# A change to a kernel

A Trainium2 kernel in Tile. Each change is traced through the code before it is run; then its result is given, and at the end why.

## The inputs

From the reference program:

~~~python
kernel_name = 'mk_conv_preact_d4_conv_nchw1024_54e504'
~~~

The reference program's inputs, by name, type and shape:

~~~text
x: float32 [1, 1024, 64, 64]
L0_conv_log_A: float32 [64]
L0_conv_dt_w: float32 [1, 64]
L0_conv_dt_b: float32 [1]
L0_conv_ln_w: float32 [64, 64]
L0_conv_ln_b: float32 [64, 64]
L1_conv_weight: float32 [1024, 1024]
L1_conv_bias: float32 [1024, 1]
L2_conv_in_proj_w: float32 [3072, 1024]
L2_conv_in_proj_b: float32 [3072]
L2_conv_dw_w: float32 [1024, 1, 3]
L2_conv_dw_b: float32 [1024]
L2_conv_dbc_w: float32 [34, 1024]
L2_conv_dbc_b: float32 [34]
L2_conv_A_log: float32 [2, 8]
L2_conv_Dparam: float32 [2]
L2_conv_mobius: float32 [2, 4]
L2_conv_out_proj_w: float32 [1024, 1024]
L2_conv_out_proj_b: float32 [1024]
L3_conv_weight: float32 [1024, 1024]
L3_conv_bias: float32 [1024, 1]
~~~

## The kernel

This version passes the check below. Parts that the changes do not touch are left out, as marked.

~~~python
from contextlib import ExitStack
import numpy as np
import concourse.bass as bass
import concourse.tile as tile
from concourse import mybir
from concourse._compat import with_exitstack
# ... lines 7 to 12 stand in the diff
PSUM = bass.MemoryType.PSUM
DRAM = bass.MemoryType.DRAM
P = 128
C = 1024
HW = 64
N = HW * HW
CT = C // P
NB = 8
FB = N // NB
TPB = FB // P
NT = N // P
R = FB // HW
HEADS, S, DH = 2, 8, 512
NF = 1 + 2 * S
OI = 3 * C // P
FAR = 1e30
# ... lines 29 to 38 stand in the diff
KH = CT // 2
OG = 2
NG = KH // OG
NP = NB // 2
QB = FB // 2
QO = OG * P
SIDES = {"P1": (0, "b11"), "P2": (1, "b21"), "P6": (4, "t2"), "P7": (5, "t3"), "P5": (3, "t1"),
         "P4": (2, "t4"), "P3": (6, "b22")}
ORDER_A = ["P1", "P2", "P6", "P7", "P5", "P4", "P3"]
ORDER_B = ["P1", "P3", "P2", "P6", "P7", "P5", "P4"]
ORDER_C = ["P1", "P3", "P2", "P5", "P6", "P7", "P4"]
ORDER_D = ["P1", "P5", "P2", "P6", "P7", "P4", "P3"]
HN = N // 2
T0 = HN // P
TR = HW // 2
TW = HW // T0
CH = 2
NPIECE = T0 // 4
_PAR = [("b1", CT), ("bin", OI), ("dww", 3 * CT), ("dwb", CT), ("bout", CT), ("b3", CT),
# ... lines 58 to 64 stand in the diff
    for name, n in spec:
        out[name] = slice(at, at + n)
        at += n
    return out, at
PAR, NPAR = _columns(_PAR)
CST, NCST = _columns(_CST)
@with_exitstack
def tile_net(ctx: ExitStack, tc: tile.TileContext, x, par_d, cst_d, w_d, w2_d, dbcw_d, out):
    nc = tc.nc
    const = ctx.enter_context(tc.tile_pool(name="const", bufs=1))
    psum = ctx.enter_context(tc.tile_pool(name="psum", bufs=2, space=PSUM))
    gemm = [None]
    def ps_tp(name):
        return psum.tile([P, FB], F32, tag="tp", name=name)
    dram = ctx.enter_context(tc.tile_pool(name="dram", bufs=1, space=DRAM))
    def ps_tile(tag, bufs, name):
        pool = psum if tag == "tp" else phase[0]
        return pool.tile([P, FB], F32, tag=tag, bufs=bufs, name=name)
    x0_d, x1_d, x2_d = (dram.tile([C, N], F32, name=f"x{i}_d") for i in range(3))
    s_d = [[[dram.tile([P, KH * OG * P], F32, name=f"s{m}_{g}_{i}_d") for i in range(4)]
            for g in range(NG)] for m in range(NW)]
    s2_d = {m: dram.tile([7, 7, P, 2 * QO], F32, name=f"s2_{m}_d") for m in (WG, WO, W3)}
    res_d = dram.tile([C, N], F32, name="res_d")
    tok_d = dram.tile([HEADS * N + NSPEC, DH + NF2], F32, name="tok_d")
    y_d = dram.tile([HEADS * N + P * NK, DH], F32, name="y_d")
    perm_d = dram.tile([HEADS * N, 1], I32, name="perm_d")
    cst = const.tile([P, NCST], F32, name="cst")
    nc.sync.dma_start(cst, cst_d)
    par = const.tile([P, NPAR], F32, name="par")
    nc.sync.dma_start(par, par_d)
    ident = cst[:, CST["ident"]]
    def pcol(name, i, rows=P):
        at = PAR[name].start + i
        return par[:rows, at : at + 1]
    X = [None] * NB
    places = [2, 3, 0, 1]
    def load(nb, d):
        at = places.pop(0)
        places.append(at)
        X[nb] = image[:, :, at * FB : (at + 1) * FB]
        nc.sync.dma_start(X[nb], d[:, nb * FB : (nb + 1) * FB].rearrange("(ct p) n -> p ct n", p=P))
    def save(nb, d):
        nc.scalar.dma_start(d[:, nb * FB : (nb + 1) * FB].rearrange("(ct p) n -> p ct n", p=P), X[nb])
# ... lines 108 to 124 left out
    def rsqrt(v, n, name, rows=P):
        r = small.tile([P, CT], F32, tag="rs_r", name=f"{name}_r")[:rows, :n]
        t = small.tile([P, CT], F32, tag="rs_t", name=f"{name}_t")[:rows, :n]
        nc.scalar.activation(r, v, AF.Ln)
        nc.scalar.activation(r, r, AF.Exp, scale=-0.5)
# ... lines 130 to 134 left out
    def moments(name, tiles, some=None, mv=None):
# ... lines 136 to 144 left out
    def norm_steps(name, mean, var, n=CT, layernorm=False, finer=False):
# ... lines 146 to 148 left out
        nc.tensor.matmul(pg[:, :n], cst[:, CST["group"]], mean, start=True, stop=True)
        yield
        d = tile_("d")
        nc.vector.tensor_tensor(d, mean, pg[:, :n], ALU.subtract)
        nc.vector.tensor_tensor(d, d, d, ALU.mult)
        nc.vector.tensor_tensor(d, d, var, ALU.add)
        if finer:
            yield
        pv = ps_tp(f"{name}_pv")
        nc.tensor.matmul(pv[:, :n], cst[:, CST["group"]], d, start=True, stop=True)
        yield
        v, bias = tile_("v"), tile_("bias")
        if layernorm:
            nc.vector.scalar_tensor_tensor(v, pv[:, :n], 1e-5, var, ALU.mult, ALU.add)
            nc.vector.tensor_scalar(v, v, 1e-10, None, ALU.add)
            centre = mean
        else:
            nc.vector.tensor_scalar(v, pv[:, :n], 1e-5, None, ALU.add)
            centre = pg[:, :n]
        scale = yield from rsqrt(v, n, f"{name}_r")
        nc.vector.scalar_tensor_tensor(bias, centre, -1.0, scale, ALU.mult, ALU.mult)
        return scale, bias
    src = const.tile([P, NK], I32, name="src")
    dst_ = const.tile([P, NK], I32, name="dst")
    nc.vector.tensor_copy(src, cst[:, CST["from"]].to_broadcast([P, NK]))
    nc.vector.tensor_copy(dst_, cst[:, CST["to"]])
    diag = const.tile([P, LC], F32, name="diag")
# ... lines 176 to 183 stand in the diff
    lines = [sorts.tile([HEADS * NT, 2, P], F32, name=f"lines{i}") for i in range(2)]
    turned_ = [sorts.tile([P, 2, HEADS * NT], F32, name=f"turned{i}") for i in range(2)]
    swap = [sorts.tile([P, 2, P // 2], F32, name=f"swap{i}") for i in range(2)]
    order_i = sorts.tile([HEADS * NT, P], I32, name="order_i")
    nc.gpsimd.iota(order_i, pattern=[[1, P]], base=0, channel_multiplier=P)
    def make_scores():
        gx, gy = cst[:, CST["gx"]], cst[:, CST["gy"]]
        m4 = par[:, PAR["mob"]].rearrange("p (h i) -> p h i", h=HEADS)
        det = small.tile([P, 2, HEADS], F32, tag="mb_det", name="mb_det")
        for i in range(2):
            nc.vector.tensor_tensor(det[:, i], m4[:, :, i], m4[:, :, 3 - i], ALU.mult)
        dd = small.tile([P, HEADS], F32, tag="mb_d", name="mb_d")
        nc.vector.tensor_tensor(dd, det[:, 0], det[:, 1], ALU.subtract)
        nc.vector.scalar_tensor_tensor(dd, dd, -1.0, dd, ALU.mult, ALU.max)
        nc.vector.tensor_scalar(dd, dd, 0.001, None, ALU.max)
        rs = yield from rsqrt(dd, HEADS, "mb")
        ms = small.tile([P, HEADS, 4], F32, tag="mb_ms", name="mb_ms")
        nc.vector.tensor_tensor(ms, m4, rs.unsqueeze(2).to_broadcast([P, HEADS, 4]), ALU.mult)
        def t(name):
            return small.tile([P, HEADS, NT], F32, tag=f"mb_{name}", name=f"mb_{name}", bufs=1)
        def tt(out, a, b, op):
            nc.vector.tensor_tensor(out, a, b, op)
        def m(i):
            return ms[:, :, i : i + 1].to_broadcast([P, HEADS, NT])
        gx, gy = (g.unsqueeze(1).to_broadcast([P, HEADS, NT]) for g in (gx, gy))
# ... lines 209 to 247 left out
        tt(wi, wi, q, ALU.subtract)
# ... lines 249 to 256 left out
        nc.tensor.transpose(pt[: HEADS * NT, :P], wr.rearrange("p h b -> p (h b)"), ident)
        nc.vector.tensor_copy(lines[0][:, 0], pt[: HEADS * NT, :P])
        nc.vector.tensor_copy(lines[0][:, 1], order_i)
    def sort_work():
        eng, bits = nc.vector, 7
        flip = cst[: HEADS * NT, CST["flip"]]
        def compare(t, new, bit):
# ... lines 264 to 266 left out
            rows, _, w = t.shape
# ... lines 268 to 270 left out
            over = swap[0][:rows, :, : w // 2]
            same = swap[1][:rows, 0, : w // 2]
            step = swap[1][:rows, 1, : w // 2]
# ... lines 274 to 281 left out
            eng.tensor_tensor(like(step), ib, ia, ALU.subtract)
# ... lines 283 to 285 left out
            eng.tensor_tensor(ib2, ib, like(step), ALU.subtract)
        def negate(v):
            eng.tensor_scalar(v, v, -1.0, None, ALU.mult)
        def turn_over(t, new):
            rows, _, w = t.shape
            yield "turn"
            pt = ps_tp("sort")
            for c in range(2):
                nc.tensor.transpose(pt[:w, c * rows : (c + 1) * rows], t[:, c], ident[:rows, :rows])
            yield "take"
            nc.scalar.copy(new.rearrange("p c w -> p (c w)"), pt[:w, : 2 * rows])
        now, other = lines
        negate(now.rearrange("p c (u s l) -> p (c u) s l", s=2, l=2)[:, :, 1])
        for k in range(1, 13):
            if k > bits:
                t, t2 = turned_
                yield from turn_over(now, t)
# ... lines 303 to 306 left out
                yield from turn_over(t, now)
# ... lines 308 to 315 left out
            elif k + 1 == bits:
# ... lines 317 to 319 left out
            elif k < 12:
# ... lines 321 to 326 left out
        for h in range(HEADS):
            r0, full = h * LC + S, (NK - 1) * LT
            perm = perm_d[h * N : (h + 1) * N]
            for idx in (src, dst_):
                nc.gpsimd.dma_start(idx[r0 : r0 + LT, : NK - 1],
                                  perm[:full].rearrange("(k r) o -> r (k o)", r=LT))
                nc.gpsimd.dma_start(idx[r0 : r0 + N - full, NK - 1 :], perm[full:])
# ... lines 334 to 348 left out
    def sum_weights(m, pool, dma, parts=2, lag=(0, 0)):
        half = KH * OG * P // parts
        for g, at in ((g, slice(i * half, (i + 1) * half)) for g in range(NG) for i in range(parts)):
# ... lines 352 to 357 left out
            yield from pause(1 + lag[0])
            s3 = t("s3")
            nc.gpsimd.tensor_tensor(s3, a[0], a[2], ALU.subtract)
            nc.gpsimd.tensor_tensor(a[2], a[2], a[3], ALU.add)
            nc.gpsimd.tensor_tensor(a[0], a[2], a[0], ALU.subtract)
            nc.gpsimd.tensor_tensor(a[1], a[1], a[0], ALU.subtract)
            yield from pause(1 + lag[1], True)
# ... lines 365 to 367 left out
    def sum_weights2(m, pool, dma, width=P, lag=(0, 0)):
        eng = nc.gpsimd
        def sub(out, a, b):
            eng.tensor_tensor(out, a, b, ALU.subtract)
        for c in range(2 * QO // width):
            at = slice(c * width, (c + 1) * width)
            w = pool.tile([P, 7, 4, width], F32, tag="s2", name=f"s2_{m}_{c}", bufs=1)
            for i, block in ((0, 0), (1, 1), (2, 3), (5, 2)):
                dma.dma_start(w[:, i], w2_d[m - NW, 4 * block : 4 * block + 4, :, at].rearrange("j p e -> p j e"))
            yield from pause(1 + lag[0])
# ... lines 378 to 381 left out
            if lag[1] is not None:
                yield from pause(1 + lag[1], True)
# ... lines 384 to 392 left out
            if lag[1] is not None:
                yield from pause(1 + lag[1], True)
# ... lines 395 to 400 left out
    with tc.issue_after(exp_ln.ins), tc.tile_pool(name="l0x", bufs=2) as lx, \
            tc.tile_pool(name="l0x2", bufs=1) as lx2, \
            tc.tile_pool(name="wsum0", bufs=1, side="right") as wsum0, \
            tc.tile_pool(name="l0", bufs=2) as l0, tc.tile_pool(name="ps0", bufs=2, space=PSUM) as ps0, \
# ... lines 405 to 424 left out
        negA = const.tile([P, S], F32, name="negA")
# ... lines 426 to 428 left out
        for t in range(T0):
            nc.gpsimd.tensor_scalar(dtm[:, t, :], cst[:, CST["row"]], pcol("dtw", t), None, ALU.mult)
# ... lines 431 to 434 left out
        def unit_stats(u, some):
            c, h = divmod(u, 2)
            for j in some:
                k, i = divmod(j, 4)
                nc.vector.bn_stats(stats[:, c * CH + k, 4 * h + i, :], half(u)[:, k, i * FB : (i + 1) * FB])
        norms = {}
        def norm_chunk(c):
# ... lines 442 to 445 left out
            norms[c] = yield from norm_steps(f"gn0_{c}", mean, var, CH, layernorm=True)
        xn, XT, PD, A, dt, PB = {}, {}, {}, {}, {}, {}
        def normalize(n):
            u, j = divmod(n, 4)
            q, k = divmod(j, CH)
            scale, bias = norms[u // 2]
            xn[n] = l0.tile([P, 2, TR, HW // 4], F32, tag=f"xn{k}", name=f"xn{n}")
            part = half(u)[:, k, :].rearrange("p (r a g w) -> p a g r w", r=TR, a=2, g=2)[:, q]
            nc.scalar.activation(xn[n], part, AF.Identity, bias=bias[:, k : k + 1], scale=scale[:, k : k + 1])
# ... lines 455 to 457 left out
        def turn_in(i, share, tag="tp"):
            u, g = divmod(i, NPIECE)
            XT[i] = l0.tile([P, 4, CH * P], F32, tag="xt", name=f"xt{i}", bufs=10)
            for b in range(2):
                pt = (psum if tag == "tp" else ps0).tile([P, FB], F32, tag=tag, name=f"xpt{i}_{b}")
                for j in range(2):
                    t = 4 * g + 2 * b + j
                    for k in range(CH):
                        nc.tensor.transpose(pt[:, (CH * j + k) * P : (CH * j + k + 1) * P],
                                            tile_in(u, t, k), ident)
                for j in range(2):
                    at = (u % 2) * T0 + 4 * g + 2 * b + j
                    to, ps = XT[i][:, 2 * b + j, :], pt[:, j * CH * P : (j + 1) * CH * P]
                    if 2 * b + j in share:
                        nc.vector.tensor_scalar(to, ps, pcol("lnw", at), pcol("lnb", at), ALU.mult, ALU.add)
                    else:
                        nc.scalar.activation(to, ps, AF.Identity, bias=pcol("lnb", at), scale=pcol("lnw", at))
        def row_dt(i):
            u, g = divmod(i, NPIECE)
            if g == 0:
                PD[u] = ps0.tile([P, FB], F32, tag="pd", name=f"pd{u}")
# ... lines 479 to 481 left out
        def decay(u, step):
            if step == 0:
# ... lines 484 to 488 left out
                nc.scalar.activation(e, e, AF.Exp, scale=-1.0)
                nc.scalar.activation(m, v, AF.Relu, bias=pcol("dtb", 0))
                nc.scalar.activation(e, e, AF.Ln, bias=1.0)
            elif step == 1:
                e, m = dt[u]
                nc.vector.tensor_tensor(m, m, e, ALU.add)
            else:
                A[u] = ps0.tile([P, FB], F32, tag="a", name=f"a{u}")
                nc.scalar.activation(A[u][:, : CH * P], dt[u][1], AF.Exp, scale=negA0[:, u % 2 : u % 2 + 1])
# ... lines 498 to 510 left out
        def turn_back(i):
            PB[i] = []
            for k in range(CH):
                pb = ps0.tile([P, FB], F32, tag="pb", name=f"pb{i}_{k}")
                for j in range(4):
                    nc.tensor.transpose(pb[:, j * P : (j + 1) * P], XT[i][:, j, k * P : (k + 1) * P], ident)
# ... lines 517 to 526 left out
        def squares(u, j, g=None):
# ... lines 528 to 533 left out
            else:
                part = half(u)[:, k, :].rearrange("p (r w) -> p r w", r=TR)[:, :, 16 * g : 16 * g + 16]
                at = h * NPIECE + g
                junk = junk[:, :FB].rearrange("p (r w) -> p r w", r=TR)
# ... lines 538 to 557 left out
        for _ in scores:
            pass
# ... lines 560 to 625 left out
        for _ in sums:
            pass
# ... lines 628 to 634 left out
        nc.vector.tensor_scalar_mul(mean1, mean1, 1.0 / N)
        nc.vector.tensor_tensor(off, mean1, mean0, ALU.subtract)
        nc.vector.tensor_tensor(off, off, off, ALU.mult)
        nc.vector.tensor_reduce(var1, sq0, AX.X, ALU.add)
        nc.vector.scalar_tensor_tensor(var1, var1, 1.0 / N, off, ALU.mult, ALU.subtract)
    for nb in range(NB // 2, NB):
        X[nb] = image[:, :, (nb - NB // 2) * FB : (nb - NB // 2 + 1) * FB]
    one_step = ExitStack()
    wpool = one_step.enter_context(tc.tile_pool(name="wts", bufs=5, reuse_waits="tile"))
# ... lines 644 to 646 left out
    def b_tile(name, k, pair):
        return bpool.tile([P, FB], F32, tag=name, name=f"{name}_{pair}_{k}")
    def b_sets(B, make, quick=False, eng=None):
        def plain(name, row, col, upto=KH):
            B.setdefault(name, [])
            for k in range(len(B[name]), upto):
# ... lines 653 to 655 left out
        def comb(name, one, two, ks, eng):
            if name not in B:
                B[name] = [b_tile(name, k, B["name"]) for k in range(KH)]
            for k in ks:
                eng.tensor_tensor(B[name][k], B[one][k], B[two][k], ALU.subtract)
# ... lines 661 to 667 left out
        for upto in (2, KH):
            plain("t1", 0, 1, upto)
            comb("t1", "t1", "b11", range(upto - 2, upto), nc.vector)
# ... lines 671 to 683 left out
    def multiply(m, B, put, add, fine=False, begun=False):
        for g in range(NG):
            one, two = ("A", "B") if turn_[0] == 0 else ("B", "A")
            turn_[0] ^= 1
            def banks(tag, what):
                return [gemm[-1].tile([P, FB], F32, tag=tag, name=f"mm{what}_{m}_{B['name']}_{g}_{i}")
                        for i in range(OG)]
            def some(to, w, name, fresh, o, ks=range(KH)):
                for k in ks:
                    nc.tensor.matmul(to[o], w[:, k, o * P : (o + 1) * P], B[name][k],
                                     start=(fresh and k == 0), stop=(k == KH - 1), skip_group_check=True)
            def product(to, i, name, fresh):
                w = weights(m, g, i)
                for o in range(OG):
                    some(to, w, name, fresh, o)
# ... lines 699 to 704 left out
            if begun and g == 0:
                a = banks(one, 1)
                wb, wa = weights(m, g, 1), weights(m, g, 0)
                for to, w, name, o, then in ((b, wb, "b21", 0, None), (b, wb, "b21", 1, True),
                                             (a, wa, "b11", 0, True), (a, wa, "b11", 1, "rest")):
                    some(to, w, name, True, o, range(2))
                    if then:
                        yield then
                for to, w, name, fn in ((b, wb, "b21", put), (a, wa, "b11", add)):
                    for o in range(OG):
                        some(to, w, name, True, o, range(2, KH))
                    out(fn, 0, 0, to)
                    yield
            else:
                yield from product(b, 1, "b21", True)
# ... lines 720 to 722 left out
                yield from product(a, 0, "b11", True)
# ... lines 724 to 726 left out
            yield from product(b, 6, "b22", True)
            out(put, 0, 1, b)
            yield
            yield from product(a, 4, "t2", False)
# ... lines 731 to 733 left out
            yield from product(b, 5, "t3", True)
            out(put, 1, 1, b)
            yield
            yield from product(a, 3, "t1", False)
# ... lines 738 to 740 left out
            yield from product(b, 2, "t4", False)
# ... lines 742 to 744 left out
    def run(pairs, mats, make, put, add, before=None, after=None, last_eng=None, fine=False, tell=False, B=None, begun=None, quick=False):
        def sets(i):
            B = begun if begun and i == 0 else {"name": f"{mats[0]}_{pairs[i]}"}
            def steps():
                if before is not None:
                    before(pairs[i])
                yield from b_sets(B, lambda t, ct, col: make(t, ct, 2 * pairs[i] + col), quick=quick or i == 0,
# ... lines 752 to 759 left out
        for i, pair in enumerate(pairs):
# ... lines 761 to 780 left out
    def normed(norm):
        def make(t, ct, nb):
            scale, bias = norm[ct]
            nc.scalar.activation(t, X[nb][:, ct, :], AF.Identity, bias=bias, scale=scale)
        return make
    def pointwise(name, m, bias_name, order, src, dst):
# ... lines 787 to 802 left out
        yield from run(order, [m], normed(norm), put, add, before, after, quick=True)
# ... lines 804 to 806 left out
        for pair in pairs:
# ... lines 808 to 816 left out
    with tc.manual_schedule(engines={E_.DVE, E_.PE, E_.Pool, E_.Activation}):
        for i, _ in enumerate(pointwise("l1", W1, "b1", [3, 2] + EARLY, x0_d, x1_d)):
# ... lines 819 to 822 left out
            elif last - 6 < i < last - 1:
                next(chain)
            elif i == last - 1:
# ... lines 826 to 832 left out
        for _ in sums:
            pass
    sum_pool.__exit__(None, None, None)
    def before2(pair):
        for nb in (2 * pair, 2 * pair + 1):
            if X[nb] is None:
                load(nb, x1_d)
    rg_pool = tc.tile_pool(name="l2r", bufs=4)
    rg_pools = [rg_pool.__enter__()]
    part, silus = {}, []
    def put2b(m, o, nb, ps):
        at = rg_pools.pop(0)
        rg_pools.append(at)
        part[o, nb] = at.tile([P, FB], F32, tag="rg", name=f"rg{o}_{nb}")
        nc.scalar.copy(part[o, nb], ps)
    def add2b(m, o, nb, ps):
        r = part.pop((o, nb))
        nc.vector.tensor_tensor(r, ps, r, ALU.add)
        silus.append((o, nb, r))
    def activate(n, dma=nc.sync):
        for o, nb, r in silus[:n]:
            nc.scalar.activation(r, r, AF.Silu, bias=pcol("bin", CT + o))
        for o, nb, r in silus[:n]:
            dma.dma_start(res_d[o * P : (o + 1) * P, nb * FB : (nb + 1) * FB], r)
        del silus[:n]
    with tc.tile_pool(name="l2a", bufs=2) as pa, tc.tile_pool(name="l2a2", bufs=1) as pa2, \
# ... lines 859 to 865 stand in the diff
        dbcb = par[:, PAR["dbcb"]]
        def tok_rows(t0, q, n, c0, h):
            return tok_d[h * N + t0 : h * N + t0 + q * P, c0 : c0 + n].rearrange("(q p) c -> p q c", p=P)
        def conv(o, nb):
            side = nb % 2
            xo = xs[o]
            n = f"{o}_{nb}"
            cv = psa.tile([P, FB], F32, tag="cv", name=f"cvp{n}", bufs=2)
            if side == 1:
                nc.vector.tensor_copy(carry[:, o, :], xo[:, 2 * FB :])
            at = side * FB
            nc.scalar.activation(cv, xo[:, at : at + FB], AF.Identity, bias=pcol("dwb", o),
                                 scale=pcol("dww", 3 * o))
            for t in (1, 2):
                nc.vector.scalar_tensor_tensor(cv, xo[:, at + t : at + t + FB], pcol("dww", 3 * o + t), cv,
                                               ALU.mult, ALU.add)
            if nb == NB - 1:
                e = end[:, o : o + 1]
                nc.vector.tensor_scalar(e, xo[:, 2 * FB : 2 * FB + 1], pcol("dww", 3 * o), pcol("dwb", o),
                                        ALU.mult, ALU.add)
                nc.vector.scalar_tensor_tensor(e, xo[:, 2 * FB + 1 :], pcol("dww", 3 * o + 1), e,
                                               ALU.mult, ALU.add)
            return o, nb, cv
        def turn(o, nb, cv):
            pair, side = divmod(nb, 2)
            h, c0 = o // KH, (o % KH) * P
            t0 = nb * FB - 1
            n = f"{o}_{nb}"
            xt = pa.tile([P, TPB, NV], F32, tag="xt", name=f"l2xt{n}", bufs=3)
# ... lines 895 to 900 left out
            if pair not in accs:
                accs[pair] = pa.tile([P, 2 * TPB + 1, HEADS * NF], F32, tag="acc", name=f"acc{pair}", bufs=2)
            acc = accs[pair][:, side * TPB : (side + 1) * TPB, :]
            old = acc if nb in done else dbcb.unsqueeze(1).to_broadcast([P, TPB, HEADS * NF])
# ... lines 905 to 907 left out
            if nb == 0:
                nc.sync.dma_start(tok_d[h * N : h * N + P - 1, c0 : c0 + P], xt[1:, 0, :])
                nc.sync.dma_start(tok_rows(t0 + P, TPB - 1, P, c0, h), xt[:, 1:, :])
            else:
                nc.sync.dma_start(tok_rows(t0, TPB, P, c0, h), xt)
        def put2a(m, o, nb, ps):
            pair, side = divmod(nb, 2)
            if side == 0:
                xs[o] = pa.tile([P, 2 + 2 * FB], F32, tag="xs", name=f"xs{o}_{pair}", bufs=4)
# ... lines 917 to 920 left out
            nc.scalar.copy(xs[o][:, 2 + side * FB : 2 + (side + 1) * FB], ps)
        CONVS = 2
        have, ready, due, due2, due3, made = set(), [], [], [], [], []
        def add2a(m, o, nb, ps):
            pair, side = divmod(nb, 2)
            part = xs[o][:, 2 + side * FB : 2 + (side + 1) * FB]
# ... lines 927 to 933 left out
            elif (o, nb - 1) in have:
                ready.append((o, nb))
        def follow():
            for c in due3:
                turn(*c)
# ... lines 939 to 943 left out
        def follow_on():
            for o, nb, ps in made:
                cv = pa.tile([P, FB], F32, tag="cv", name=f"cv{o}_{nb}", bufs=4)
# ... lines 947 to 949 left out
        def finish(pair):
            n = 2 * TPB
            yield
            acc = accs[pair].rearrange("p b (h f) -> p b h f", h=HEADS)
            if pair == NP - 1:
# ... lines 955 to 957 left out
                nc.tensor.transpose(pe[:CT, :P], end, ident)
                et = pa.tile([CT, P], F32, name="end_t", bufs=1)
                nc.scalar.copy(et, pe[:CT, :P])
                for h in range(HEADS):
                    nc.sync.dma_start(tok_d[h * N + N - 1 : h * N + N, :DH].rearrange("a (b c) -> (a b) c", c=P),
                                      et[h * KH : (h + 1) * KH, :])
                pz = ps_tp("end_dbc")
                for o in range(CT):
                    nc.tensor.matmul(pz[:1, : HEADS * NF], end[:, o : o + 1], both[:, o, P:], start=(o == 0), stop=(o == CT - 1))
                nc.vector.tensor_tensor(accs[pair][:1, n], pz[:1, : HEADS * NF], dbcb[:1], ALU.add)
                n += 1
            def t(name):
                w = pa.tile([P, 2 * TPB + 1, HEADS], F32, tag=f"sp_{name}", name=f"sp_{name}{pair}", bufs=1)
                return w[:, :n]
            f = acc[:, :n]
            v, m, e, u, d = t("v"), t("m"), t("e"), t("u"), t("d")
            nc.vector.tensor_copy(v, f[:, :, :, 0])
            nc.vector.tensor_scalar(m, v, 0.0, None, ALU.max)
            nc.scalar.activation(e, v, AF.Abs)
            nc.scalar.activation(e, e, AF.Exp, scale=-1.0)
            nc.vector.tensor_scalar(u, e, 1.0, None, ALU.add)
            nc.vector.tensor_scalar(d, u, -1.0, None, ALU.add)
            nc.vector.tensor_tensor(d, e, d, ALU.subtract)
            nc.vector.reciprocal(v, u)
            nc.vector.tensor_tensor(d, d, v, ALU.mult)
# ... lines 983 to 1002 stand in the diff
            nc.gpsimd.tensor_copy(both[:, :, :P], ident.unsqueeze(1).to_broadcast([P, CT, P]))
            nc.gpsimd.memset(row, 0.0)
            ends, i, chain = iter(()), -1, None
            for half in run(EARLY + LATE, [WX], normed(norm2), put2a, add2a, before2,
                            last_eng=nc.vector, fine=True, tell=True, begun=begun):
                if len(norm2) < CT:
                    n = len(SECOND)
                    if chain is None:
                        moments("gn2b", SECOND, range(2, 4), mv2)
                        chain = norm_steps("gn2b", mv2[:, 0, :n], mv2[:, 1, :n], n, finer=True)
                        turns = 0
                    turns += 1
                    if turns < 3:
                        next(chain), next(chain)
                    else:
                        columns(SECOND, finish_of(chain), norm2)
                if half:
                    if coming[0] == "take":
                        sort_on(True, 0)
                    if due3:
                        turn(*due3.pop(0))
                elif half is False:
                    turned = bool(due3)
                    follow()
                    follow_on()
                if half is not None:
                    continue
                i += 1
                if i > 14 and i % 14 == 4:
                    ends = finish(i // 14 - 1)
                next(ends, None)
                if coming[0] != "turn" or not turned:
                    sort_on(True, (0, 0, 0, 1, 3, 1, 0, 2, 0, 2, 3, 3, 0, 0)[i % 14])
            while coming[0] is not None:
                sort_on(True, 1)
            forget(EARLY)
            units = run([3, 2] + EARLY, [WR], normed(norm2), put2b, add2b, before2, fine=True, B=last_B[0])
            total, first, given = NP * 2 * NG * 7, 13, 0
            def next_units(upto):
                nonlocal given
                if given < upto:
                    given += 1
                    next(units, None)
            while ready or due or due2 or due3:
                follow()
                next_units(8)
                next_units(8)
                follow_on()
# ... lines 1051 to 1067 stand in the diff
            rows[k] = g = pgat.tile([P, DH + NF2], F32, tag="g", name=f"g{k}")
            nc.gpsimd.indirect_dma_start(
                out=g[:, :], out_offset=None, in_=tok_d[:, :],
                in_offset=bass.IndirectOffsetOnAxis(ap=src[:, k : k + 1], axis=0),
# ... lines 1072 to 1087 stand in the diff
            nc.vector.scalar_tensor_tensor(D, R, cj, cst[:, CST["far"]], ALU.subtract, ALU.max)
# ... lines 1089 to 1096 stand in the diff
            nc.tensor.matmul(pg, bts, cd.rearrange("p s t -> p (s t)"), start=True, stop=True)
            return pg
        def weigh(k, pg):
            E = decay_.pop(k)
            Ef = E.rearrange("p s t -> p (s t)")
            nc.vector.tensor_tensor(Ef, Ef, pg, ALU.mult)
            K = pg[:, :LC]
            nc.vector.tensor_reduce(K, E.rearrange("p s t -> p t s"), AX.X, ALU.add)
            for h in range(HEADS):
                at = slice(h * LC, (h + 1) * LC)
                nc.vector.tensor_tensor(G2[k % 2][at, at], K[at], diag[at], ALU.add)
        def apply(k):
            py = psb.tile([P, FB], F32, tag="y", name=f"py{k}")
            nc.tensor.matmul(py, G2[k % 2], rows.pop(k)[:, :DH], start=True, stop=True)
            if k + 1 < NK:
                for h in range(HEADS):
                    nc.scalar.copy(rows[k + 1][h * LC : h * LC + S, :DH], py[h * LC : h * LC + S])
            y = pb.tile([P, DH], F32, tag="y", name=f"y{k}")
            nc.scalar.copy(y, py)
            return y
        def scatter(k, y):
            nc.gpsimd.indirect_dma_start(
                out=y_d[:, :], out_offset=bass.IndirectOffsetOnAxis(ap=dst_[:, k : k + 1], axis=0),
                in_=y[:, :], in_offset=None,
            )
        sums = (None for m in (WO, W3) for _ in sum_weights2(m, ph, nc.sync, 64, lag=(1, None)))
        pgs = {}
        with tc.manual_schedule(engines={E_.DVE, E_.PE, E_.Pool, E_.Activation}):
            while given < first:
                next_units(total)
# ... lines 1127 to 1129 left out
            for k in range(-1, NK + 1):
                upto = first + (k + 2) * (total - first) // (NK + 2)
                turned = turn_rows(k + 1) if k + 1 < NK else None
# ... lines 1133 to 1136 left out
                if k + 2 < NK:
                    step_sums(k + 2)
                next_units(upto)
                y = apply(k - 1) if k > 0 else None
                if 0 <= k < NK:
                    pgs[k] = cross(k)
                if k + 1 < NK:
# ... lines 1144 to 1146 left out
                if 4 < k + 5 < NK:
                    gather(k + 5)
                next_units(upto)
# ... lines 1150 to 1153 left out
            while given < total:
                next_units(total)
# ... lines 1156 to 1158 left out
            for _ in sums:
                pass
# ... lines 1161 to 1170 left out
    def two_steps(jobs, norm2):
# ... lines 1172 to 1176 left out
        at = {}
        held = {}
# ... lines 1179 to 1182 left out
        def tile_of(j, name):
            if (j, name) not in held:
                held[j, name] = bq.tile([P, KH, FB], F32, tag="b", name=f"q{name}_{jobs[j][1]}_{jobs[j][2]}")
# ... lines 1186 to 1188 left out
        def rows_of(d, row, nb, k0=0, n=KH):
            r0 = (row * KH + k0) * P
            return d[r0 : r0 + n * P, nb * FB : (nb + 1) * FB].rearrange("(k p) n -> p k n", p=P)
        def fetch(d, pair, row, col, key):
            held[key] = t = xq.tile([P, KH, FB], F32, tag="x", name="x" + "_".join(map(str, key)))
            (nc.scalar if key[0] else nc.sync).dma_start(t, rows_of(d, row, 2 * pair + col))
        def less(eng, to, a, b):
            eng.tensor_tensor(to, a, b, ALU.subtract)
        def fill(j, name, row, col, k):
            scale, bias = (norm3 if kinds[j] == "last" else norm2)[row * KH + k]
            nc.scalar.activation(tile_of(j, name)[:, k], held[j, "x", name][:, k], AF.Identity,
                                 bias=bias, scale=scale)
        def comb(j, to, a, b, k):
            less(nc.vector, tile_of(j, to)[:, k], tile_of(j, a)[:, k], tile_of(j, b)[:, k])
# ... lines 1203 to 1211 left out
        def gate(j, name, row, col, k, step):
# ... lines 1213 to 1217 left out
            elif step == 1:
                pt = ps_tp(f"ypt{pair}_{name}{k}")
                for q in range(TPB):
                    nc.tensor.transpose(pt[:, q * P : (q + 1) * P],
                                        held[j, "y", name][:, q, k * P : (k + 1) * P], ident)
# ... lines 1223 to 1225 left out
        def load_y(j, name, row, col):
            held[j, "y", name] = t = yq.tile([P, TPB, DH], F32, tag="y", name=f"yq{jobs[j][2]}_{name}")
            nb = 2 * jobs[j][2] + col
            nc.scalar.dma_start(t, y_d[row * N + nb * FB : row * N + (nb + 1) * FB, :].rearrange(
# ... lines 1230 to 1246 left out
        def plan(j):
# ... lines 1248 to 1274 left out
            for (slot, to, a, b), kk in zip(late, ks):
                for i, k in enumerate(kk):
                    on(slot + i, comb, j, to, a, b, k)
            def alias(to, old):
                held[j, to] = tile_of(j, old)
# ... lines 1280 to 1286 left out
            def add_in(eng, to, a, row, col):
                x, y = piece(tile_of(j, to), row, col), piece(tile_of(j, a), row, col)
                eng.tensor_tensor(x, x, y, ALU.add)
            q0 = 7 * max(order.index("P5"), order.index("P7") if order is ORDER_D else 0)
            for row, col, slot in ((0, 0, 3), (1, 1, 9), (1, 0, 11), (0, 1, 13)) if order is ORDER_C else ():
                on(q0 + slot, add_in, nc.gpsimd, "D", "Q", row, col)
                for to in "DQ":
                    on(q0 + 7 + slot, add_in, nc.gpsimd, to, "Z", row, col)
            for row, col, slot, both in ((0, 0, 3, False), (1, 1, 8, False), (1, 0, 10, True),
# ... lines 1296 to 1298 left out
                if kind == "out":
                    on(q0 + slot + (1 if both else 2), add_in, nc.gpsimd, "D", "Z", row, col)
            top = "D" if kind == "out" else "Z"
# ... lines 1302 to 1317 left out
            if kind == "last":
                c0 = 7 if order is ORDER_D else 0
                done = (("C", 0, 0, {0: c0 + 20, 1: c0 + 22, 2: c0 + 24, 3: c0 + 26}), ("Q", 1, 1, {2: 41, 3: 43, 0: 45, 1: 47}),
                        ("V", 1, 0, {2: 48, 3: 49, 0: 50, 1: 52}), ("Z", 0, 1, {2: 53, 3: 54, 0: 55, 1: 56}))
            elif final:
                done = (("C", 0, 0, {0: 27, 1: 28, 2: 29, 3: 30}), ("Q", 1, 1, {2: 51, 3: 52, 0: 53, 1: 54}),
                        ("D", 0, 1, {2: 41, 3: 42, 0: 43, 1: 44}), ("V", 1, 0, {2: 53, 3: 54, 0: 55, 1: 56}))
            else:
                done = (("C", 0, 0, {0: 27, 1: 29, 2: 31, 3: 33}), ("Q", 1, 1, {2: 47, 3: 49, 0: 51, 1: 53}),
                        ("D", 0, 1, {2: 48, 3: 50, 0: 52, 1: 54}), ("V", 1, 0, {2: 55, 3: 57, 0: 59, 1: 61}))
            for name, row, col, when in done:
                nb = 2 * pair + col
                if quick:
                    first = {"C": 8 + c0, "Q": 30, "V": 37, "Z": 48}[name] if kind == "last" else min(when.values()) - 12
                    on(first, fetch, src_d, pair, row, col, (j, "x", name))
                for k, slot in when.items():
# ... lines 1334 to 1345 left out
                    if kind == "last":
                        on(slot + (0 if final else 2), lambda name=name, nb=nb, k=k, o=o: (
                            nc.sync if final else nc.scalar).dma_start(
                                out[o * P : (o + 1) * P, nb * FB : (nb + 1) * FB], tile_of(j, name)[:, k]))
# ... lines 1350 to 1366 left out
        def emit(j, outer, kind, row, col, ps):
            fresh = {"P1": "Z", "P5": "Q"}
            if jobs[j][0] == "out":
                fresh["P3"] = "D"
            if outer in fresh:
                to = piece(tile_of(j, fresh[outer]), row, col)
                if kind == "put":
                    nc.scalar.copy(to, ps)
                else:
                    nc.vector.tensor_tensor(to, ps, to, ALU.add)
            elif kind == "put" and outer in ("P2", "P7"):
                to = piece(tile_of(j, "C" if outer == "P2" else "V"), row, col)
                nc.vector.tensor_tensor(to, ps, piece(tile_of(j, "Z"), row, col), ALU.add)
            else:
                to = piece(tile_of(j, {"P2": "C", "P6": "Z", "P7": "V", "P4": "V", "P3": "Z"}[outer]), row, col)
                nc.vector.tensor_tensor(to, ps, to, ALU.add)
            if outer == "P7" and orders[j] is ORDER_C:
                to = piece(tile_of(j, "Q"), row, col)
                nc.vector.tensor_tensor(to, ps, to, ALU.add)
# ... lines 1386 to 1413 left out
        for slot in range(min(at), max(max(at), end + 6) + 1):
# ... lines 1415 to 1418 left out
                j, s = divmod(step, 7)
                outer = orders[j][s]
                product(j, outer, ("P1", "P5", "P2", "P4", "P6", "P3", "P7")[i])
            for f in at.get(slot, ()):
                f()
    with tc.manual_schedule(engines={E_.DVE, E_.PE, E_.Pool, E_.Activation}):
        two_steps([job for pair in range(NP) for job in (("gate", WG, pair), ("out", WO, pair))]
                  + [("last", W3, pair) for pair in range(NP)], norm2)
def _side():
    i = np.arange(HW)
    r = np.float64(np.float32(1) / np.float32(HW - 1))
    t = (i * r).astype(np.float32)
    a = (1 - t.astype(np.float64)).astype(np.float32)
    lin = (i * r - a.astype(np.float64)).astype(np.float32)
    lin[-1] = 1
    return lin
def _constants():
    c = np.zeros((P, NCST), np.float32)
    p, j = np.arange(P)[:, None], np.arange(P)[None, :]
    c[:, CST["ident"]] = p == j
    h, r = np.divmod(p, LC)
    t = np.arange(LC)[None, :]
    c[:, CST["fold"]] = r == t
    c[:, CST["same"]] = h == j // LC
    c[:, CST["upto"]] = (t < S) | (r <= t)
# ... lines 1444 to 1452 stand in the diff
    c[:, CST["row"]] = p // TW == j // TW
    s = 1 - 2 * ((np.arange(P)[:, None] >> np.arange(6)[None, :]) & 1)
    s[:, 5] = 1
    c[:, CST["flip"]] = np.concatenate([s[:, :1], -s[:, :1], s[:, :5] * s[:, 1:]], axis=1)
    lin = _side()
    c[:, CST["gx"]] = np.tile(lin, HW).reshape(NT, P).T
    c[:, CST["gy"]] = np.repeat(lin, HW).reshape(NT, P).T
    return c
_OUT = (1, C, HW, HW)
def kernel(**inputs):
    import concourse.bacc as _bacc
    from concourse.bass_utils import run_bass_kernel_spmd as _run
    g = {k: np.asarray(v) for k, v in inputs.items()}
    def cols(a):
        return a.reshape(-1, P).T
    def rows(a):
        return np.broadcast_to(a.reshape(1, -1), (P, a.size))
    par = np.zeros((P, NPAR), np.float32)
    par[:, PAR["b1"]] = cols(g["L1_conv_bias"])
    par[:, PAR["bin"]] = cols(g["L2_conv_in_proj_b"])
    par[:, PAR["dww"]] = g["L2_conv_dw_w"].reshape(CT, P, 3).transpose(1, 0, 2).reshape(P, 3 * CT)
    par[:, PAR["dwb"]] = cols(g["L2_conv_dw_b"])
    par[:, PAR["bout"]] = cols(g["L2_conv_out_proj_b"])
    par[:, PAR["b3"]] = cols(g["L3_conv_bias"])
    def pixels(a):
        return a.reshape(2, TR, 4, 4, 4).transpose(1, 3, 0, 2, 4).reshape(P, 2 * T0)
    par[:, PAR["logA"]] = np.repeat(g["L0_conv_log_A"].reshape(2, TR), TW, axis=1).T
    par[:, PAR["lnw"]] = pixels(g["L0_conv_ln_w"])
    par[:, PAR["lnb"]] = pixels(g["L0_conv_ln_b"])
    par[:, PAR["dtw"]] = np.tile(g["L0_conv_dt_w"].reshape(4, TW, 4).transpose(1, 0, 2).reshape(TW, T0), (TR, 1))
    par[:, PAR["dtb"]] = rows(g["L0_conv_dt_b"])
    par[:, PAR["Alog"]] = np.repeat(g["L2_conv_A_log"], LC, axis=0)
    par[:, PAR["D"]] = np.repeat(g["L2_conv_Dparam"], LC)[:, None]
    par[:, PAR["mob"]] = rows(g["L2_conv_mobius"])
    par[:, PAR["dbcb"]] = rows(g["L2_conv_dbc_b"])
# ... lines 1488 to 1493 left out
    arrays = {
        "x": g["x"].reshape(C, N),
        "par": par,
        "cst": _constants(),
        "w": np.stack([halves(w) for w in (g["L1_conv_weight"], *g["L2_conv_in_proj_w"][: 2 * C].reshape(2, C, C))]),
        "w2": np.stack([quarters(w) for w in (g["L2_conv_in_proj_w"][2 * C :], g["L2_conv_out_proj_w"],
# ... lines 1500 to 1502 left out
    arrays = {f"in_{k}_dram": np.ascontiguousarray(v) for k, v in arrays.items()}
    nc = _bacc.Bacc("TRN2", target_bir_lowering=False, num_devices=1)
    args = [nc.dram_tensor(k, v.shape, F32, kind="ExternalInput").ap() for k, v in arrays.items()]
    out = nc.dram_tensor("out_0_dram", (C, N), F32, kind="ExternalOutput").ap()
# ... lines 1507 to 1510 left out
~~~

## The check

Each version is built for the chip and then run in the instruction-level simulator with its race detector on. The run must end, and the outputs must be finite and agree with the reference within bounds. A version can fail by a data race, a semaphore race, a deadlock, NaN or inf, wrong values, a read of memory that it has not written, or a refusal by the build. The simulator fills memory that was never written with NaN and refuses most reads of bytes that still belong to an earlier tile. Tile gives a tile its slot at its first write; tiles of one tag take their slots in the order in which the code first writes them, while other ready work may be reordered; a deadlock over slots is found when the kernel is built. The race detector takes semaphore waits and drains, with what follows from them, as order. Queue order serves between TensorE's matmuls and transposes, except in the row-tile case below; on another engine it does not order a compute instruction's write after an earlier compute instruction's read, whatever the distance. It also counts as data races, when nothing orders them, two engines on one PSUM bank and 32-partition quadrant, reads included; two matmuls from different row tiles of one tiling mode into one bank and quadrant; and two Pool instructions in which different Q7 cores both read or both write the same 16 partitions, the cores being counted from each operand's start partition. A wait on an engine's compute instruction covers its earlier compute instructions. Most reads of SBUF or PSUM bytes last written under another tensor's name are refused, padding included.

## Change 1, to the kernel above

~~~diff
--- before.py
+++ after.py
@@ -7,6 +7,7 @@
 F32 = mybir.dt.float32
 BF16 = mybir.dt.bfloat16
 I32 = mybir.dt.int32
+F32R = mybir.dt.float32r
 AF = mybir.ActivationFunctionType
 ALU = mybir.AluOpType
 AX = mybir.AxisListType
@@ -29,10 +30,11 @@
 LC = P // HEADS
 LT = LC - S
 NK = -(-N // LT)
-NF2 = 3 * HEADS * S
 HS = HEADS * S
-BW = 64 + NF2
-MW = 66
+KW, MW = 4 * HS, 66
+NF2 = 9 * HS
+CF, BF, DT = 0, KW, 2 * KW
+HI, LO = {CF: (0, 2), BF: (0, 1)}, {CF: (1, 3), BF: (2, 3)}
 NSPEC = HEADS * S + 1
 W1, WX, WR, WG, WO, W3 = range(6)
 NW = 3
@@ -58,7 +60,7 @@
         ("logA", 2), ("lnw", NT), ("lnb", NT), ("dtw", T0), ("dtb", 1),
         ("Alog", S), ("D", 1), ("mob", 4 * HEADS), ("dbcb", HEADS * NF)]
 _CST = [("ident", P), ("fold", LC), ("same", P), ("upto", LC), ("far", LC), ("eye", LC), ("eye8", S),
-        ("spec", NF2), ("from", 1), ("to", NK), ("group", P), ("row", P),
+        ("from", 1), ("to", NK), ("group", P), ("row", P),
         ("gx", NT), ("gy", NT), ("flip", 7)]
 def _columns(spec):
     at, out = 0, {}
@@ -176,8 +178,11 @@
     nc.vector.tensor_scalar(diag, cst[:, CST["eye"]], pcol("D", 0), None, ALU.mult)
     with tc.tile_pool(name="spec", bufs=1) as sp:
         rows = sp.tile([NSPEC, DH + NF2], F32, name="spec")
-        nc.gpsimd.memset(rows[:, :DH], 0.0)
-        nc.gpsimd.tensor_copy(rows[:, DH:], cst[:NSPEC, CST["spec"]])
+        nc.gpsimd.memset(rows, 0.0)
+        for at in (BF, CF):
+            for j in HI[at]:
+                c = DH + at + j * HS
+                nc.gpsimd.tensor_copy(rows[:HS, c : c + HS], ident[:HS, :HS])
         nc.sync.dma_start(tok_d[HEADS * N :, :], rows)
     sort_pool = tc.tile_pool(name="sort", bufs=1, side="right")
     sorts = sort_pool.__enter__()
@@ -859,7 +864,7 @@
             tc.tile_pool(name="ps2a", bufs=1, space=PSUM) as psa:
         NV = P + HEADS * NF
         both = pa.tile([P, CT, NV], F32, name="both", bufs=1)
-        row = pa2.tile([P, 2 * TPB + 1, HEADS, NF2], F32, name="row", bufs=1)
+        row = pa2.tile([P, TPB, HEADS, NF2], F32, name="row", bufs=1)
         carry = pa.tile([P, CT, 2], F32, name="carry", bufs=1)
         end = pa.tile([P, CT], F32, name="end", bufs=1)
         xs, done, accs = {}, {}, {}
@@ -983,20 +988,32 @@
             nc.scalar.activation(u, u, AF.Ln)
             nc.vector.tensor_tensor(u, u, d, ALU.add)
             nc.vector.tensor_tensor(u, u, m, ALU.add)
-            nc.vector.tensor_copy(row[:, :n, :, HS], u)
-            t0 = pair * 2 * FB - 1
-            for h in range(HEADS):
-                nc.vector.tensor_tensor(row[:, :n, h, h * S : (h + 1) * S], f[:, :, h, 1 : 1 + S],
-                                        u[:, :, h].unsqueeze(2).to_broadcast([P, n, S]), ALU.mult)
-                c0 = (2 * HEADS + h) * S
-                nc.vector.tensor_copy(row[:, :n, h, c0 : c0 + S], f[:, :, h, 1 + S :])
-                if pair == 0:
-                    nc.sync.dma_start(tok_d[h * N : h * N + P - 1, DH:], row[1:, 0, h, :])
-                    nc.sync.dma_start(tok_rows(t0 + P, 2 * TPB - 1, NF2, DH, h), row[:, 1 : 2 * TPB, h, :])
-                else:
-                    nc.sync.dma_start(tok_rows(t0, 2 * TPB, NF2, DH, h), row[:, : 2 * TPB, h, :])
-                if n > 2 * TPB:
-                    nc.sync.dma_start(tok_d[h * N + N - 1 : h * N + N, DH:], row[:1, 2 * TPB, h, :])
+            nc.vector.tensor_tensor(f[:, :, :, 1 : 1 + S], f[:, :, :, 1 : 1 + S],
+                                    u.unsqueeze(3).to_broadcast([P, n, HEADS, S]), ALU.mult)
+            for b0 in range(0, n, TPB):
+                if b0:
+                    yield
+                q = min(TPB, n - b0)
+                nc.vector.tensor_copy(row[:, :q, :, DT], u[:, b0 : b0 + q])
+                for h in range(HEADS):
+                    for at, c in ((BF, 1), (CF, 1 + S)):
+                        v = f[:, b0 : b0 + q, h, c : c + S]
+                        parts = row[:, :q, h, at : at + KW].rearrange(
+                            "p b (a c) -> p b a c", c=HS)[:, :, :, h * S : (h + 1) * S]
+                        (hi, hi2), (lo, lo2) = ([parts[:, :, j] for j in which[at]] for which in (HI, LO))
+                        nc.vector.tensor_scalar(hi.bitcast(I32), v.bitcast(I32), 12, 12, ALU.logical_shift_right,
+                                                ALU.logical_shift_left)
+                        nc.vector.tensor_tensor(lo, v, hi, ALU.subtract)
+                        nc.gpsimd.tensor_copy(hi2, hi)
+                        nc.gpsimd.tensor_copy(lo2, lo)
+                    t0 = pair * 2 * FB + b0 * P - 1
+                    if t0 < 0:
+                        nc.sync.dma_start(tok_d[h * N : h * N + P - 1, DH:], row[1:, 0, h, :])
+                        nc.sync.dma_start(tok_rows(t0 + P, q - 1, NF2, DH, h), row[:, 1:q, h, :])
+                    elif q < TPB:
+                        nc.sync.dma_start(tok_d[h * N + N - 1 : h * N + N, DH:], row[:1, 0, h, :])
+                    else:
+                        nc.sync.dma_start(tok_rows(t0, q, NF2, DH, h), row[:, :q, h, :])
         forget(LATE)
         with tc.manual_schedule(engines={E_.DVE, E_.PE, E_.Pool, E_.Activation}):
             nc.sync.dma_start(both[:, :, P:], dbcw_d)
@@ -1051,17 +1068,17 @@
                 next_units(8)
                 activate(len(silus))
             for _ in finish(NP - 1):
-                pass
+                next_units(10)
     sort_pool.__exit__(None, None, None)
     with tc.tile_pool(name="l2r2", bufs=6) as prg, tc.tile_pool(name="l2g", bufs=6) as pgat, tc.tile_pool(name="l2b", bufs=2) as pb, tc.tile_pool(name="l2h", bufs=1) as ph, \
             tc.tile_pool(name="ps2b", bufs=1, space=PSUM) as psb:
         rg_pools[:] = [prg] * 6 + rg_pools * 4
         G2 = [ph.tile([P, P], F32, name=f"G{i}") for i in range(2)]
-        B2 = [(ph.tile([MW, P], F32, name=f"bts{i}"), ph.tile([MW, S, LC], F32, name=f"cd{i}"))
+        B2 = [(ph.tile([MW, P], F32R, name=f"bts{i}"), ph.tile([MW, S, LC], F32R, name=f"cd{i}"))
               for i in range(2)]
         for g in (*G2, *B2[0], *B2[1]):
-            nc.gpsimd.memset(g, 0.0)
-        eye8 = cst[: HEADS * S, CST["eye8"]]
+            nc.gpsimd.memset(g.bitcast(F32), 0.0)
+        eye8 = cst[:KW, CST["eye8"]]
         turn = cst[:, CST["ident"].start : CST["fold"].stop]
         rows, decay_, steps_ = {}, {}, {}
         def gather(k):
@@ -1072,16 +1089,17 @@
             )
         def step_sums(k):
             steps_[k] = ds = pb.tile([P, LC], F32, tag="ds", name=f"ds{k}")
-            nc.scalar.activation(ds, cst[:, CST["upto"]], AF.Identity, scale=rows[k][:, DH + HS : DH + HS + 1])
+            nc.scalar.activation(ds, cst[:, CST["upto"]], AF.Identity, scale=rows[k][:, DH + DT : DH + DT + 1])
         def turn_rows(k):
             pr = ps_tp(f"pr{k}")
-            R, BC, D = pr[:, :LC], pr[:BW, LC : LC + P + LC], pr[:, 2 * LC + P : 3 * LC + P]
-            nc.tensor.matmul(BC, rows[k][:, DH + NF2 - BW :], turn, start=True, stop=True)
+            R, BC, D = pr[:, :LC], pr[:, LC : LC + P + LC], pr[:, 2 * LC + P : 3 * LC + P]
+            nc.tensor.matmul(BC, rows[k][:, DH + CF : DH + CF + 2 * KW].bitcast(F32R), turn.bitcast(F32R),
+                             start=True, stop=True)
             nc.tensor.matmul(R, cst[:, CST["same"]], steps_.pop(k), start=True, stop=True)
             return R, BC, D
         def spread_decay(k, R, BC, D):
             bts, cd = B2[k % 2]
-            nc.vector.tensor_copy(bts[:HS], BC[64 : 64 + HS, :P])
+            nc.vector.tensor_copy(bts[:KW], BC[KW:, :P])
             cj = pb.tile([P, 1], F32, tag="cj", name=f"cj{k}")
             nc.vector.scalar_tensor_tensor(D, R, 1.0, cst[:, CST["eye"]], ALU.mult, ALU.mult,
                                            accum_out=cj)
@@ -1089,8 +1107,8 @@
             E = decay_[k] = pb.tile([P, S, LC], F32, tag="E", name=f"E{k}")
             nc.vector.tensor_tensor(E, D.unsqueeze(1).to_broadcast([P, S, LC]),
                                     negA.unsqueeze(2).to_broadcast([P, S, LC]), ALU.mult)
-            nc.vector.tensor_tensor(cd[:HS], BC[64 + 2 * HS : 64 + 3 * HS, P:].unsqueeze(1).to_broadcast([HS, S, LC]),
-                                    eye8.unsqueeze(2).to_broadcast([HS, S, LC]), ALU.mult)
+            nc.vector.tensor_tensor(cd[:KW], BC[:KW, P:].unsqueeze(1).to_broadcast([KW, S, LC]),
+                                    eye8.unsqueeze(2).to_broadcast([KW, S, LC]), ALU.mult)
         def cross(k):
             bts, cd = B2[k % 2]
             pg = psb.tile([P, FB], F32, tag="g", name=f"pg{k}")
@@ -1444,9 +1462,7 @@
     c[:, CST["far"]] = np.where((r >= S) & (t >= S) & (t < r), FAR, 0)
     c[:, CST["eye"]] = (r == t) & (r >= S)
     i = np.arange(HEADS * S)
-    c[: HEADS * S, CST["eye8"]] = np.tile(np.eye(S), (HEADS, 1))
-    c[i, CST["spec"].start + i] = 1
-    c[i, CST["spec"].start + 2 * HS + i] = 1
+    c[:KW, CST["eye8"]] = np.tile(np.eye(S), (KW // S, 1))
     c[:, CST["from"]] = HEADS * N + np.where(r < S, h * S + r, HEADS * S)
     c[:, CST["to"]] = HEADS * N + np.arange(NK)[None, :] * P + p
     c[:, CST["group"]] = (p // 32 == j // 32) / 32
~~~

### Trace

1. The hunks in order.
 - Adds `F32R`.
 - Constants: HS=16, `KW`=64, `MW`=66, `NF2`=144 (was 48), `CF`=0, `BF`=64, `DT`=128, with the `HI`/`LO` slot tables.
 - `_CST` loses `spec`.
 - The `spec` tile is zeroed whole and receives identity blocks.
 - `row` goes from 9 blocks × 2 × 48 to 4 blocks × 2 × 144.
 - `finish` splits B and C into high and low parts, in passes of `TPB`=4 blocks with a new `yield`.
 - The last `finish` loop advances `next_units(10)`.
 - `bts`/`cd` become F32R, are memset through an F32 view, and `eye8` grows to 64 rows.
 - `step_sums` reads column DT, `turn_rows` makes 128 output rows in F32R, and `spread_decay` uses 64 rows.
 - `_constants` fills `eye8` and drops `spec`.

2. Does the split lose bits? `hi` is `v` shifted right by 12, then left by 12. That keeps sign, 8 exponent bits and 11 mantissa bits. The Trainium skill's page on DVE scalar operands and raw-bit mode says logical shifts are exact on the 32-bit lane. Both views are I32 of the same width, so no conversion enters. `lo = v - hi` is exact, with at most 12 significant bits. A reduced-mantissa format that holds 12 significant bits carries both exactly.

3. Do the four products make B·C? C slots are hi, lo, hi, lo (`HI[CF]`=(0,2), `LO[CF]`=(1,3)). B slots are hi, hi, lo, lo. The slotwise sum is hh + hl + lh + ll, which is B·C.
 For special rows, a B row has 1 in slots 0 and 1, which picks C hi + lo. A C row has 1 in slots 0 and 2, which picks B hi + lo. Special against special shares only slot 0, giving 1. The algebra closes.

4. Who writes every byte of `row` before the DMA? `nc.gpsimd.memset(row, 0.0)` comes before the `run` loop that starts `finish`. Head h writes columns `j*16 + h*8 .. +8` of each 64-column group, plus DT. Other-head columns and 129..143 stay zero, because later passes write the same places. All 144 columns of each sent row are therefore defined, and all 656 columns in the special rows.

5. The pass loop by hand.
 - Pair 0, b0=0: t0=-1, sending tokens 0..126 from `row[1:, 0]` and 127..510 from `row[:, 1:4]`. At b0=4, t0=511, so tokens 511..1022.
 - Pair 1, b0=0: t0=1023.
 - Pair 3, n=9: b0=4 gives 3583..4094. At b0=8, q=1, t0=4095, which takes the `q < TPB` branch and writes row N-1 from `row[:1, 0]`.
 All 4096 tokens per head are covered once. `u[:, b0 : b0 + q]` is [P,q,2], matching `row[:, :q, :, DT]`.

6. Suspicion: block 8 of the last acc is written visibly only on partition 0. The instructions before this loop already read column 0 of `f`, on all partitions and blocks, through `nc.vector.tensor_copy(v, f[:, :, :, 0])`. Any filling would be in lines 955 to 957, left out. The change adds no wider read: the old multiply also covered `f[:, :, h, 1 : 1 + S]` for all partitions.

7. `row` has one buffer and is rewritten at the second pass while DMAs may still read it. It is a Tile tile, and Tile orders the DVE and Pool writes after those DMA reads with semaphores. The Pool copies `hi2` and `lo2` start at partition 0 on 128 partitions, so every core keeps its own sixteen. They read DVE results across engines, which again needs a Tile wait. No race remains here.

8. The in-place multiply writes `f` columns 1..8 with both operands [P,n,2,8]. Block step 34 is twice head step 17, so the dims fold to [2n,17],[8,1]; `u` folds likewise. C columns 9..16 and column 0 are untouched, and `v` was copied first.

9. Does an added `yield` leave a `finish` unfinished? It needs three `next` calls for n=8. The loop starts one at i=18, 32 and 46 and calls `next(ends, None)` on each following i, fourteen to a period. Each one completes before the next begins.

10. The final `finish` yields three times, each allowing one unit up to 10. Visible `multiply` order, with two units per product (total = 4·2·2·7 = 112 agrees), puts (0,0) near unit 2, (0,1) at 6 and (1,1) at 10. That makes six `rg` tiles on a pool of 4.
 Is that a slot deadlock? If `given` reached 8, the `while` loop ran at least three times. Its second pass ended at 6 units, so if the hidden add of (0,0) falls at unit 4, `activate(len(silus))` has emitted the activation and DMA of tiles 1 and 2. Tiles 5 and 6 then take those slots. With fewer passes `given` stays at 9 or below, before the third put.
 Afterwards `[prg] * 6 + rg_pools * 4` puts tiles 7..12 in the new pool, and tile 13 waits on tile 3, the former distance of ten. The exact add lines 720 to 726 are left out; nothing visible forms a cycle.

11. `turn_rows`: the stationary operand is `rows[k][:, 512:640]`, [128,128]. The moving operand is `turn`, ident plus fold, 192 columns. Output is `pr[:, 64:256]`; R is 0:64 and D is 256:320, all in one 2 KiB bank.
 R's later `start=True` clears status bits only. The Trainium skill's PSUM page says bits, not data, are cleared, so BC survives; neither group accumulates afterwards.

12. `bts[:KW]` copies PSUM partitions 64..127 to SBUF 0..63, with quadrant-aligned starts. `cd` uses C rows 0..63 with `eye8`, which `np.tile(np.eye(S), (8, 1))` fills as 64×8. Row j·16+h·8+s has residue s, the wanted state. The fold adds both heads, but the other head's entry in each column is zero, so hi and lo remain exact. Rows 64 and 65 come from the memset and contribute zero.

13. F32R legality. Both operands of each changed matmul are F32R. `bts` and `cd` are written by VectorE into F32R tiles, and the R matmul stays F32. `rows` and `turn` reach F32R by bitcast after DMA, with values already representable. The memsets go through `bitcast(F32)`. Whether the builder demands a rounding producer for bitcast operands or memset rows, the Trainium skill does not say; this is the residual build risk.

14. Space: `row` grows by 1152 B in its phase and gathered rows by 384 B × 6 = 2304 B in the later phase, while `cst` shrinks by 192 B. The total cannot be formed, since pool sizes are left out.

15. Stale names: `BW` goes with its two printed uses, and `spec` goes with its reader and both constant lines. The old `HS` column for the step becomes DT in both writer and `step_sums`. No removed name is still read in the printed lines.

16. Weighing: no certain fault was met. The riskiest new access is the F32R read of gathered `rows`. Its bytes come from the zeroed `row` and the fully memset `spec`, and the 12-bit split keeps the products exact. Lesser risks are a build refusal over F32R producers or space, then the third put at unit 10. The forecast is a pass.

Verdict before the run: it passes the check (chance of passing: 75 in 100).

### Result

The version deadlocked.

~~~text
DeadlockException: Deadlock detected!
Tile rg4_7_6747 (needed by I-6748, InstTensorCopy from kernel.py::852) is waiting for a slot of tag 'rg' of pool 'l2r' (bufs=4); all of that tag's slots are held by rg0_7_6614, rg1_7_6616, rg4_6_6654, rg5_6_6656.
Tile w2_1_5_7205 (needed by I-7206, InstDMACopy from kernel.py::687) is waiting for a slot of tag 'w' of pool 'wts' (bufs=5); all of that tag's slots are held by w2_0_2_6837, w2_1_0_6989, w2_1_1_6911, w2_1_4_7142, w2_1_6_7051.
Tile s2_4_1_7073 (needed by I-7074, InstDMACopy from kernel.py::381) is waiting for a slot of tag 's2' of pool 'l2h' (bufs=1); all of that tag's slots are held by s2_4_0_6884.
If the tiles on a line above must be live at the same time, raise bufs= for their tag or give some of them another tag.
  line 1523, in kernel: with tile.TileContext(nc) as tc:
~~~

## Trying a fix

The first line of the message has the fault: `rg4_7` needs a slot of `l2r` (bufs=4), all held by `rg0_7`, `rg1_7`, `rg4_6`, `rg5_6`. With two units per product, `out(put, 1, 1, b)` after product 5 falls at unit 10. By then block (0,1) and block (1,0), whose put likely stands in lines 731 to 733, hold two tiles each. Their adds likely follow products 3 and 2, after this put, so `add2b` and `activate` cannot free a slot. The `w2_1_5` and `s2_4_1` waits likely follow from the stalled stream. The change set this off with `next_units(10)` in the last `finish` loop; before it, no unit past 8 ran ahead of `prg`. The put of (1,1) must wait for `prg`. A cap of 8 restores that; `bufs=6` would cost 4096 B per partition.

~~~diff
--- before.py
+++ after.py
@@ -1069,5 +1069,5 @@
                 activate(len(silus))
             for _ in finish(NP - 1):
-                next_units(10)
+                next_units(8)
     sort_pool.__exit__(None, None, None)
     with tc.tile_pool(name="l2r2", bufs=6) as prg, tc.tile_pool(name="l2g", bufs=6) as pgat, tc.tile_pool(name="l2b", bufs=2) as pb, tc.tile_pool(name="l2h", bufs=1) as ph, \
~~~

With the cap at 8, six `rg` tiles are made before `prg` opens, two of them already activated, so four slots serve. `rg4_7` then becomes the first of six tiles in `prg`, as `[prg] * 6 + rg_pools * 4` had it before the change. No space is added. What remains is a fault the deadlock may have hidden: the F32R operands reached by bitcast, or values in the split B and C rows. A pass is likelier than not. Chance of passing: 77 in 100.

The patched version was refused by the build.

~~~text
DOES NOT COMPILE: [INTERNAL_ERROR] [NCC_INLA001] Unhandled exception with message: === BIR verification failed ===
Reason: Instruction output is consumed by FP32r matmult I-6866 but is not rounded to FP32r
Instruction: I-98
Opcode: DMACopy
Instruction Source: (DMACopy: I-98)Source Kernel "kernel:"File "kernel.py",line 94
Output index: 0
Argument AP:
Access Pattern: [[922,128],[1,922]]
Offset: 0
Memory Location: {cst_97}@SB<0,16512>(128x3688)#Internal DebugInfo: <cst_97||[128, 922]>
[cut]
~~~

### A second try, on top of the first

The run shows that the slot fault is gone; the build now reaches a fault that it hid. `DMACopy` I-98 fills `cst`, 922 columns, and the FP32r matmul I-6866 reads it. That is `turn.bitcast(F32R)` in `turn_rows`: a bitcast renames the bytes, while the verifier wants a producer that writes FP32r. `rows[k]` has the same slip, since `nc.scalar.copy` in `apply` writes it as F32. The `memset` through `g.bitcast(F32)` is another that may be refused, because `cross` reads `bts` and `cd`, rows 64 and 65 included, as F32R. The message is cut, so it may have named more. The change brought all three in. The transposing matmul can go back to F32, as rounding whole gathered rows would spoil their first `DH` columns. `bts` and `cd` stay F32R, zeroed by VectorE copies that write F32R.

~~~diff
--- before.py
+++ after.py
@@ -1077,6 +1077,9 @@
         B2 = [(ph.tile([MW, P], F32R, name=f"bts{i}"), ph.tile([MW, S, LC], F32R, name=f"cd{i}"))
               for i in range(2)]
-        for g in (*G2, *B2[0], *B2[1]):
-            nc.gpsimd.memset(g.bitcast(F32), 0.0)
+        for g in G2:
+            nc.gpsimd.memset(g, 0.0)
+        for bts, cd in B2:
+            nc.vector.tensor_copy(bts, G2[0][:MW])
+            nc.vector.tensor_copy(cd, G2[0][:MW, :LC].unsqueeze(1).to_broadcast([MW, S, LC]))
         eye8 = cst[:KW, CST["eye8"]]
         turn = cst[:, CST["ident"].start : CST["fold"].stop]
@@ -1094,6 +1097,5 @@
             pr = ps_tp(f"pr{k}")
             R, BC, D = pr[:, :LC], pr[:, LC : LC + P + LC], pr[:, 2 * LC + P : 3 * LC + P]
-            nc.tensor.matmul(BC, rows[k][:, DH + CF : DH + CF + 2 * KW].bitcast(F32R), turn.bitcast(F32R),
-                             start=True, stop=True)
+            nc.tensor.matmul(BC, rows[k][:, DH + CF : DH + CF + 2 * KW], turn, start=True, stop=True)
             nc.tensor.matmul(R, cst[:, CST["same"]], steps_.pop(k), start=True, stop=True)
             return R, BC, D
~~~

Every printed writer of an F32R matmul operand is now a VectorE instruction with an F32R output, and the DMA-filled tiles feed F32 matmuls only. The F32 transpose carries the high and low parts unchanged, so the four slot products still sum to B times C. No tile is added. What remains is a producer rule in the cut part of the message, or values that first show in the simulator. A pass is likely. Chance of passing: 80 in 100.

The patched version passed the check.

The run confirms that capping the units at 8 and feeding `turn_rows` F32 operands clear both build faults; the patched version was not run on a chip. It gives up the ninth and tenth units during the last `finish`, and the F32R transposing matmul; `cross` keeps F32R. "The `memset` through `g.bitcast(F32)` is another" is not proven: the printed refusal names the `DMACopy` into `cst`. That "`rows[k]` has the same slip" is inferred in the same way from the code and is not named by the printed part of the message. The placing of puts and adds guessed at left-out lines.

## Why change 1 failed

The first rule comes from the code and the message: a slot's release must not itself have to wait for the write that waits for the slot. Here the activations and DMAs that free the four held tiles are written behind the put of `rg4_7`, and behind work that waits for it, inside `tc.manual_schedule`. The `pass` in the last `finish` loop protected the kernel before. Later units ran after `rg_pools[:] = [prg] * 6 + rg_pools * 4`.

The second rule comes from the refusal: a matmul may not read as F32R an operand that a `DMACopy` fills as F32 from a kernel input, as `cst` is filled here. A bitcast renames the bytes and rounds nothing, even where the values are already representable. The F32 transposing matmul protected the kernel before. Both faults stop the build, so no program exists and nothing reaches a chip.

The trace in hindsight. Step 10 went wrong. It raised the right question, "Is that a slot deadlock?", but counted "six `rg` tiles on a pool of 4" from puts (0,0), (0,1) and (1,1). It missed the put for (1,0): by unit 10 there are eight requests, not six. The printed `r = part.pop((o, nb))` already required that put, though not its place: every piece that is added must first be put, and there are four pieces, two tiles each.

The step then let tiles 5 and 6 take the slots of tiles 1 and 2, which used up the releases it had counted, and put tiles 7 to 12 in the new pool; with ten units, tiles 7 and 8 are drawn from `l2r` before that pool exists. It closed on "nothing visible forms a cycle", though no `activate` stands between `next_units(10)` and the pool change.

Step 13 named the second fault as a risk: bitcast operands without a rounding producer. It leaned on "values already representable", but the build goes by the type that the producer writes. Step 16 ranked the builder's refusal among the "Lesser risks" and forecast a pass.

To carry over. When a change advances a generator further before a new pool is put in rotation, count every tile it requests, including the puts implied by later pops, against `bufs`, and check that each needed release is written before the request or can run without it. For a matmul operand bitcast to F32R, look up every instruction that writes its tile and the type it writes.
